# A change to a kernel

A Trainium2 kernel in raw Bass. Each change is traced through the code before it is run; then its result is given, and at the end why.

## The inputs

The reference program's inputs, by name, type and shape:

~~~text
x: float32 [32, 512, 256]
adj: int32 [32, 512, 512]
L0_gnn_W: float32 [256, 256]
L0_gnn_a: float32 [512, 1]
L1_gnn_W: float32 [256, 256]
L1_gnn_a: float32 [1, 512]
L2_gnn_w_rel1: float32 [2, 256, 256]
L2_gnn_w_root1: float32 [256, 256]
L2_gnn_b1: float32 [256]
L2_gnn_w_rel2: float32 [2, 256, 256]
L2_gnn_w_root2: float32 [256, 256]
L2_gnn_b2: float32 [256]
L3_gnn_W: float32 [256, 256]
L3_gnn_a: float32 [512, 1]
~~~

## The kernel

This version passes the check below. Parts that the changes do not touch are left out, as marked.

~~~python
from contextlib import ExitStack
import concourse.bass as bass
from concourse import mybir
F32 = mybir.dt.float32
F32R = mybir.dt.float32r
BF16 = mybir.dt.bfloat16
I32 = mybir.dt.int32
ALU = mybir.AluOpType
ACT = mybir.ActivationFunctionType
P = 128
SLOTS = 2
MASKED = -(2.0 ** 53)
SLOPE = 0.2
EPS = 1e-5
# ... lines 15 to 21 stand in the diff
        assert next(program, "over") == "over"
def build(nc, x, adj, gat_w, gat_a, conv_rel, conv_root, conv_bias, out):
    B, N, D = x.shape
    T = N // P
    K = D // P
    ROUNDS = B // SLOTS
    WS = D + 2
    DMA = 16
    ctx = ExitStack()
    with ctx:
        def sb(name, shape, dt=F32):
            return ctx.enter_context(nc.sbuf_tensor(name, shape, dt))
        def slots(name, shape, dt=F32):
            return [sb(f"{name}_{s}", shape, dt) for s in range(SLOTS)]
# ... lines 36 to 40 left out
        kind = slots("kind", [P, T, N], BF16)
        pen = slots("pen", [P, T, N], BF16)
        pen_turned = slots("pen_turned", [P, T, N], BF16)
        edge = slots("edge", [P, T, N], F32R)
        xs = slots("xs", [P, T, D])
        h = slots("h", [P, T, D])
        h_hi = slots("h_hi", [P, T, D], F32R)
        h_lo = slots("h_lo", [P, T, D], F32R)
        ht_hi = slots("ht_hi", [P, K, N], F32R)
        ht_lo = slots("ht_lo", [P, K, N], F32R)
        score = slots("score", [P, T, N])
        prob = slots("prob", [P, T, N])
        turned_prob = slots("turned_prob", [P, T, N])
        sum_hi = slots("sum_hi", [P, K, N], F32R)
        sum_lo = slots("sum_lo", [P, K, N], F32R)
        result = [score[s][:, :, D:2 * D] for s in range(SLOTS)]
        stats = slots("stats", [P, T, 6])
# ... lines 58 to 65 stand in the diff
        row_sum = slots("row_sum", [P, T])
        inv_sum = slots("inv_sum", [P, T])
        degree = slots("degree", [P, T])
        inv_degree = slots("inv_degree", [P, T])
        wg_hi = [sb(f"wg_hi_{i}", [P, K, WS], F32R) for i in range(3)]
        wg_lo = [sb(f"wg_lo_{i}", [P, K, WS], F32R) for i in range(3)]
# ... lines 72 to 75 left out
        wa = sb("wa", [P, 3, K, 2])
        ident = sb("ident", [P, P])
        ident16 = sb("ident16", [P, P], BF16)
# ... lines 79 to 89 stand in the diff
        wa_done = sem("wa_done")
        w_hi_done = sem("w_hi_done")
        weights_ready = sem("weights_ready")
        def sems_of(**events_per_graph):
            return [sems(name) for name in events_per_graph]
# ... lines 95 to 113 stand in the diff
            for i, (lh, ll, rh, rl) in enumerate(pairs):
                pe.matmul(acc, lh, rh, start=(first and i == 0), stop=False)
                pe.matmul(acc, lh, rl, start=False, stop=False)
                mm = pe.matmul(acc, ll, rh, start=False, stop=(last_stop and i == len(pairs) - 1))
            return mm
# ... lines 119 to 127 left out
        def _(sp):
# ... lines 129 to 140 left out
            for i, w in enumerate((gat_w[0], gat_w[1], gat_w[2], conv_root[0], conv_rel[0][1],
                                   conv_root[1], conv_rel[1][1])):
                sp.dma_start(raw(i), w.rearrange("(k p) o -> p k o", p=P)).then_inc(weights_in, DMA)
            for i, a in enumerate(gat_a):
                sp.dma_start(vectors[:, i, :], a.rearrange("(q a) b -> q (a b)", q=1).to_broadcast([P, 2 * D]))\
                    .then_inc(weights_in, DMA)
            for c in range(2):
                sp.dma_start(bias_raw[:, c, :], conv_bias[c].rearrange("(q d) -> q d", q=1))\
                    .then_inc(weights_in, DMA)
# ... lines 150 to 158 left out
            for s in range(SLOTS):
# ... lines 160 to 214 stand in the diff
                        pool.wait_ge(relu_ready[s], 4 * n + t + 1)
                        pool.tensor_tensor(xs[s][:, t, :], xs[s][:, t, :], score[s][:, t, 0:D], ALU.add)\
                            .then_inc(x_ready[s], 1)
                    elif what == "out" and layer == 3:
                        pool.wait_ge(elu_ready[s], 6 * n + 2 + t + 1)
                        pool.tensor_tensor(result[s][:, t, :], xs[s][:, t, :], score[s][:, t, 0:D], ALU.add)\
# ... lines 221 to 268 stand in the diff
                for what, t in BACK_STEPS[layer]:
                    e = 12 * n + 4 * g + t + 1
# ... lines 271 to 279 stand in the diff
                                       bias=neg_max[s][:, t:t + 1], accum_out=row_sum[s][:, t:t + 1])\
# ... lines 281 to 307 stand in the diff
                    act.activation(score[s][:, half, :], ps[s][:, half, :], ACT.Copy).then_inc(root_ready[s], 1)
                    yield
# ... lines 310 to 323 stand in the diff
            dve.wait_ge(w1_turned, 1)
            dve.tensor_copy(raw(W1), ps[0][:, 0:K, 0:D]).then_inc(wa_done, 1)
# ... lines 326 to 342 left out
            for hi, _, full in splits:
                dve.tensor_copy(hi, full).then_inc(w_hi_done, 1)
            dve.wait_ge(w_hi_done, len(splits))
# ... lines 346 to 368 stand in the diff
                own = 1 if layer == 3 else 0
                if layer == 0:
# ... lines 371 to 380 stand in the diff
                    dve.wait_ge(pent_ps[s], n + 1)
                    dve.wait_ge(q_ready[s], 12 * n + 4)
# ... lines 383 to 397 stand in the diff
                own = 1 if layer == 3 else 0
                penalties = pen_turned if layer == 3 else pen
                for what, t in BACK_STEPS[layer]:
# ... lines 401 to 407 stand in the diff
                                dve.wait_ge(pen_ready[s], 2 * n + g + 1)
# ... lines 409 to 415 stand in the diff
                        dve.memset(settled[:], 0.0)
                        dve.tensor_tensor_reduce(score[s][:, t, :], prob[s][:, t, :], penalties[s][:, t, :],
                                                 -1.0, -LOWEST, ALU.add, ALU.min, neg_max[s][:, t:t + 1])\
                            .then_inc(q_ready[s], 1)
                    elif what == "copy":
                        dve.wait_ge(p_ready[s], e)
                        dve.reciprocal(inv_sum[s][:, t:t + 1], row_sum[s][:, t:t + 1]).then_inc(inv_ready[s], 1)
                        if layer == 3:
                            dve.wait_ge(wh_ready[s], 3 * n + g + 1)
                            dve.wait_ge(inv_ready[s], e)
                            dve.tensor_scalar(h[s][:, t, :], h[s][:, t, :], inv_sum[s][:, t:t + 1], None, ALU.mult)\
                                .then_inc(scaled_ready[s], 1)
# ... lines 428 to 434 stand in the diff
                        y = score[s][:, t, 0:D]
# ... lines 436 to 555 stand in the diff
                            pe.wait_ge(scaled_ready[s], 4 * n + 4)
                            pe.wait_ge(p_ready[s], 12 * n + 4 * g + 4)
                        else:
                            pe.wait_ge(pt_ready[s], 8 * n + 4 * g + t + 1)
                        for j in range(T):
                            if layer == 3:
# ... lines 562 to 588 stand in the diff
                        acc = ps[s][:, half, i * D:(i + 1) * D]
                        split3(pe, acc, [(ht_hi[s][:, k, cols], ht_lo[s][:, k, cols],
# ... lines 591 to 593 left out
                        mm = pe.matmul(acc, ones_row[:], bias_lo[:, c, :], start=False, stop=True)
                    mm.then_inc(root_ps[s], 1)
# ... lines 596 to 604 stand in the diff
                                           start=(i == 0 and t == 0), stop=(i == 1 and t == T - 1))
                    mm.then_inc(agg_ps[s], 1)
# ... lines 607 to 615 stand in the diff
                        mm = split3(pe, ps[s][:, 2 + half, i * D:(i + 1) * D],
                                    [(sum_hi[s][:, k, cols], sum_lo[s][:, k, cols],
                                      wc_hi[2 * c + 1][:, k, :], wc_lo[2 * c + 1][:, k, :]) for k in range(K)])
# ... lines 619 to 626 stand in the diff
def kernel(**inputs):
# ... lines 628 to 643 left out
~~~

## The check

Each version is built for the chip and then run in the instruction-level simulator with its race detector on. The run must end, and the outputs must be finite and agree with the reference within bounds. A version can fail by a data race, a semaphore race, a deadlock, NaN or inf, wrong values, a read of memory that it has not written, or a refusal by the build. The simulator fills memory that was never written with NaN and refuses most reads of bytes that still belong to an earlier tile.

## Change 1, to the kernel above

~~~diff
--- before.py
+++ after.py
@@ -15,7 +15,7 @@
 LOWEST = -3.0e38
 GAT_OF_LAYER = {0: 0, 1: 1, 3: 2}
 def interleave(*programs):
-    turns = sorted(((i + 0.5) / steps, which) for which, (_, steps) in enumerate(programs) for i in range(steps))
+    turns = sorted((at, which) for which, (_, times) in enumerate(programs) for at in times)
     for _, which in turns:
         next(programs[which][0])
     for program, _ in programs:
@@ -58,8 +58,6 @@
         mean_var = slots("mean_var", [P, T, 2])
         var_eps = slots("var_eps", [P, T])
         rstd = slots("rstd", [P, T])
-        mean_rstd = slots("mean_rstd", [P, T])
-        neg_mean_rstd = slots("neg_mean_rstd", [P, T])
         sd = slots("sd", [P, T, 2])
         own_slope = slots("own_slope", [P, T])
         neg_max = slots("neg_max", [P, T])
@@ -79,11 +77,12 @@
         ones_row = sb("ones_row", [1, P], F32R)
         ones_col = sb("ones_col", [P, 2], F32R)
         settled = sb("settled", [P, 1])
-        eps_t = sb("eps_t", [P, T])
         half_t = sb("half_t", [P, T])
-        zero_t = sb("zero_t", [P, T])
         ps = [ctx.enter_context(nc.psum_tensor(f"ps_{s}", [P, T, 512], F32)) for s in range(SLOTS)]
         assert T == 4 and K == 2 and D == 256 and N == 512
+        BANK = (3, 0, 1, 2)
+        def other(s):
+            return turned_prob[s][:, T - 1, :]
         weights_in = sem("weights_in")
         consts = sem("consts")
         w1_turned = sem("w1_turned")
@@ -95,19 +94,21 @@
         x_in, adj_in, out_stored, kind_ready, pen_ready, edge_ready = sems_of(
             x_in=DMA, adj_in=DMA, out_stored=DMA, kind_ready=1, pen_ready=2, edge_ready=1)
         pent_ps, pent_ready, deg_ps, deg_ready, stats_ready, mv_ready = sems_of(
-            pent_ps=1, pent_ready=1, deg_ps=1, deg_ready=2, stats_ready=4, mv_ready=4)
-        ln_step, h_ready, ht_ps, hth_ready, htl_ready, wh_ps = sems_of(
-            ln_step=16, h_ready=16, ht_ps=5, hth_ready=5, htl_ready=5, wh_ps=3)
-        sd_ready, wh_ready, own_slope_ready, bc_ps, slope_ready, leaky_ready = sems_of(
-            sd_ready=3, wh_ready=3, own_slope_ready=3, bc_ps=3, slope_ready=12, leaky_ready=12)
-        q_ready, p_ready, inv_ready, scaled_ready, pt_ps, pt_ready = sems_of(
-            q_ready=12, p_ready=12, inv_ready=12, scaled_ready=4, pt_ps=8, pt_ready=8)
-        att_ps, relu_ready, elu_exp, elu_clamped, elu_ready, x_ready = sems_of(
-            att_ps=12, relu_ready=4, elu_exp=4, elu_clamped=8, elu_ready=6, x_ready=16)
-        hh_ready, hl_ready, agg_ps, agh_ready, agl_ready, root_ps = sems_of(
-            hh_ready=2, hl_ready=2, agg_ps=4, agh_ready=4, agl_ready=4, root_ps=4)
-        root_ready, rel_ps, u_ready, ce_ready, h1_ready = sems_of(
-            root_ready=4, rel_ps=4, u_ready=4, ce_ready=4, h1_ready=2)
+            pent_ps=1, pent_ready=1, deg_ps=1, deg_ready=2, stats_ready=8, mv_ready=8)
+        eps_ready, rstd_ready, xn_ready, ht_ps, hth_ready, htl_ready = sems_of(
+            eps_ready=8, rstd_ready=8, xn_ready=16, ht_ps=10, hth_ready=10, htl_ready=10)
+        sd_ps, sd_ready, own_slope_ready, other_ps, other_ready, wh_ps = sems_of(
+            sd_ps=3, sd_ready=3, own_slope_ready=3, other_ps=3, other_ready=3, wh_ps=3)
+        wh_ready, slope_ready, leaky_ready, q_ready, p_ready, inv_ready = sems_of(
+            wh_ready=3, slope_ready=12, leaky_ready=12, q_ready=12, p_ready=12, inv_ready=12)
+        scaled_ready, pt_ps, pt_ready, att_ps, relu_ready, elu_exp = sems_of(
+            scaled_ready=4, pt_ps=8, pt_ready=8, att_ps=12, relu_ready=4, elu_exp=4)
+        elu_clamped, elu_ready, x_ready, hh_ready, hl_ready, agg_ps = sems_of(
+            elu_clamped=8, elu_ready=6, x_ready=16, hh_ready=4, hl_ready=4, agg_ps=4)
+        agh_ready, agl_ready, root_ps, root_ready, rel_ps, u_ready = sems_of(
+            agh_ready=4, agl_ready=4, root_ps=4, root_ready=4, rel_ps=4, u_ready=4)
+        ce_ready, h1_ready = sems_of(
+            ce_ready=4, h1_ready=4)
         def first(n):
             return isinstance(n, int) and n == 0
         def split3(pe, acc, pairs, last_stop=True, first=True):
@@ -160,55 +161,67 @@
                 store(s, ROUNDS - 1)
             for s in range(SLOTS):
                 sp.wait_ge(out_stored[s], DMA * ROUNDS)
-        ROWS = "s0 s1 e0 s2 e1 c0 s3 e2 c1 p0 e3 c2 p1 o0 c3 p2 o1 p3 o2 o3"
-        COLUMNS = "s0 s1 e0 s2 e1 c0 s3 e2 c1 e3 c2 c3 p0 p1 o0 p2 o1 p3 o2 o3"
-        WORDS = dict(s="score", e="exp", c="copy", p="product", o="out")
-        BACK_STEPS = {layer: [(WORDS[w[0]], int(w[1])) for w in (COLUMNS if layer == 3 else ROWS).split()]
+        WORDS = dict(s="score", e="exp", c="copy", p="product", o="out", w="weights", v="values")
+        PLAN = {
+            "front": [0.0, 1.5, 3.0, 4.0, 5.0, 6.5],
+            "rows": dict(s0=0.0, s1=1.5, w0=1.6, e0=2.0, s2=3.0, e1=3.5, v0=4.0, c0=4.2, s3=4.5, e2=5.0, c1=5.5,
+                         p0=5.7, e3=6.5, c2=7.0, p1=7.2, o0=8.0, c3=8.2, p2=8.7, o1=9.5, p3=10.2, o2=11.0, o3=12.5),
+            "columns": dict(s0=0.0, s1=1.5, w0=1.6, e0=2.0, s2=3.0, e1=3.5, v0=4.0, c0=4.2, s3=4.5, e2=5.0, c1=5.5,
+                            e3=6.5, c2=6.7, c3=7.0, p0=7.5, p1=9.0, o0=9.2, p2=10.5, o1=10.7, p3=12.0, o2=12.2,
+                            o3=14.0),
+            "norm": [0.0, 1.5],
+            "conv": [0.0, 1.0, 2.0, 3.5, 5.0, 6.7, 8.5, 10.0, 11.3, 12.6],
+        }
+        LASTS = dict(front=8.0, rows=13.5, columns=15.0, norm=3.0, conv=14.0)
+        BACK_STEPS = {layer: [(WORDS[w[0]], int(w[1])) for w in PLAN["columns" if layer == 3 else "rows"]]
                       for layer in (0, 1, 3)}
-        FRONT, BACK, CONV = 5, 20, 11
-        BEHIND = 3
-        def run(eng, front, back, conv):
-            def segment(i, s, n):
-                return [(front(s, 0, n), FRONT), (back(s, 0, n), BACK), (front(s, 1, n), FRONT),
-                        (back(s, 1, n), BACK), (conv(s, 0, n), CONV), (conv(s, 1, n), CONV),
-                        (front(s, 3, n), FRONT), (back(s, 3, n), BACK)][i]
-            for i in range(8):
-                interleave(segment(i, 0, 0), *([segment(i + BEHIND - 8, 1, 0)] if i + BEHIND >= 8 else []))
+        KINDS = ["front", "rows", "front", "rows", "norm", "conv", "conv", "front", "columns"]
+        STARTS = [sum(LASTS[kind] for kind in KINDS[:i]) for i in range(len(KINDS) + 1)]
+        HALFWAY = 4
+        def times(i, offset):
+            plan = PLAN[KINDS[i]]
+            return [STARTS[i] + offset + at for at in (plan.values() if isinstance(plan, dict) else plan)]
+        def run(eng, front, back, norm, conv):
+            def segments(which, s, n, offset):
+                every = [lambda: front(s, 0, n), lambda: back(s, 0, n), lambda: front(s, 1, n),
+                         lambda: back(s, 1, n), lambda: norm(s, n), lambda: conv(s, 0, n), lambda: conv(s, 1, n),
+                         lambda: front(s, 3, n), lambda: back(s, 3, n)]
+                return [(every[i](), times(i, offset)) for i in which]
+            late, early = range(HALFWAY, len(KINDS)), range(HALFWAY)
+            whole = range(len(KINDS))
+            second = STARTS[-1] - STARTS[HALFWAY]
+            interleave(*segments(whole, 0, 0, 0), *segments(early, 1, 0, second))
             with eng.Fori(1, ROUNDS) as n:
-                for i in range(8):
-                    j = i + BEHIND
-                    interleave(segment(i, 0, n), segment(j - 8, 1, n) if j >= 8 else segment(j, 1, n - 1))
-            for j in range(BEHIND, 8):
-                interleave(segment(j, 1, ROUNDS - 1))
+                interleave(*segments(late, 1, n - 1, -STARTS[HALFWAY]), *segments(whole, 0, n, 0),
+                           *segments(early, 1, n, second))
+            interleave(*segments(late, 1, ROUNDS - 1, 0))
         @block.gpsimd
         def _(pool):
             pool.memset(ident[:], 0.0).then_inc(consts, 1)
             pool.memset(ident16[:], 0.0).then_inc(consts, 1)
             pool.memset(ones_row[:].bitcast(F32), 1.0).then_inc(consts, 1)
             pool.memset(ones_col[:].bitcast(F32), 1.0).then_inc(consts, 1)
-            pool.memset(eps_t[:], EPS).then_inc(consts, 1)
             pool.memset(half_t[:], -0.5).then_inc(consts, 1)
-            pool.memset(zero_t[:], 0.0).then_inc(consts, 1)
-            pool.wait_ge(consts, 7)
+            pool.wait_ge(consts, 5)
             for m in (ident, ident16):
                 pool.affine_select(out=m[:], in_=m[:], compare_op=ALU.not_equal, fill=1.0, base=0,
                                    pattern=[[-1, P]], channel_multiplier=1).then_inc(consts, 1)
-            def layernorm_columns(s, layer, n):
-                k = 4 * layer
-                pool.wait_ge(mv_ready[s], 4 * n + layer + 1)
-                pool.tensor_tensor(var_eps[s][:], mean_var[s][:, :, 1], eps_t[:], ALU.add).then_inc(ln_step[s], 1)
-                pool.wait_ge(ln_step[s], 16 * n + k + 1)
-                pool.tensor_tensor(rstd[s][:], var_eps[s][:], half_t[:], ALU.pow).then_inc(ln_step[s], 1)
-                pool.wait_ge(ln_step[s], 16 * n + k + 2)
-                pool.tensor_tensor(mean_rstd[s][:], mean_var[s][:, :, 0], rstd[s][:], ALU.mult)\
-                    .then_inc(ln_step[s], 1)
-                pool.wait_ge(ln_step[s], 16 * n + k + 3)
-                pool.tensor_tensor(neg_mean_rstd[s][:], zero_t[:], mean_rstd[s][:], ALU.subtract)\
-                    .then_inc(ln_step[s], 1)
+            def rstd_of(s, layer, half, n):
+                two = slice(2 * half, 2 * half + 2)
+                pool.wait_ge(eps_ready[s], 8 * n + 2 * layer + half + 1)
+                pool.tensor_tensor(rstd[s][:, two], var_eps[s][:, two], half_t[:, two], ALU.pow)\
+                    .then_inc(rstd_ready[s], 1)
             def front(s, layer, n):
-                layernorm_columns(s, layer, n)
-                for _ in range(FRONT):
-                    yield
+                rstd_of(s, layer, 0, n)
+                yield
+                rstd_of(s, layer, 1, n)
+                for _ in PLAN["front"][1:]:
+                    yield
+            def norm(s, n):
+                rstd_of(s, 2, 0, n)
+                yield
+                rstd_of(s, 2, 1, n)
+                yield
             def back(s, layer, n):
                 for what, t in BACK_STEPS[layer]:
                     if what == "out" and layer == 0:
@@ -221,48 +234,48 @@
                             .then_inc(x_ready[s], 1)
                     yield
             def conv(s, c, n):
-                if c == 0:
-                    layernorm_columns(s, 2, n)
-                pool.wait_ge(hh_ready[s], 2 * n + c + 1)
-                pool.tensor_tensor(h_lo[s][:], h[s][:], h_hi[s][:].bitcast(F32), ALU.subtract)\
-                    .then_inc(hl_ready[s], 1)
-                for _ in range(CONV - 1):
-                    yield
-                if c == 1:
-                    for half in range(2):
+                yield
+                for half in range(2):
+                    if c == 1:
+                        two = slice(2 * half, 2 * half + 2)
+                        pool.wait_ge(hh_ready[s], 4 * n + 2 * c + half + 1)
+                        pool.tensor_tensor(h_lo[s][:, two, :], h[s][:, two, :], h_hi[s][:, two, :].bitcast(F32),
+                                           ALU.subtract).then_inc(hl_ready[s], 1)
+                    yield
+                for _ in range(5):
+                    yield
+                for half in range(2):
+                    if c == 1:
                         pool.wait_ge(elu_ready[s], 6 * n + half + 1)
                         for i in range(2):
                             t = 2 * half + i
                             pool.tensor_tensor(xs[s][:, t, :], xs[s][:, t, :], prob[s][:, half, i * D:(i + 1) * D],
                                                ALU.add).then_inc(x_ready[s], 1)
-                yield
-            run(pool, front, back, conv)
+                    yield
+            run(pool, front, back, norm, conv)
         @block.scalar
         def _(act):
-            act.wait_ge(consts, 9)
-            def normalise(s, layer, n):
-                act.wait_ge(ln_step[s], 16 * n + 4 * layer + 4)
-                for t in range(T):
-                    act.activation(h[s][:, t, :], xs[s][:, t, :], ACT.Relu, scale=rstd[s][:, t:t + 1],
-                                   bias=neg_mean_rstd[s][:, t:t + 1]).then_inc(h_ready[s], 1)
-            def turned_hi(s, turn, n):
-                act.wait_ge(ht_ps[s], 5 * n + turn + 1)
-                act.activation(ht_hi[s][:], ps[s][:, 0:K, :], ACT.Copy).then_inc(hth_ready[s], 1)
+            act.wait_ge(consts, 7)
+            def turned_hi(s, turn, half, n, what):
+                nodes = slice(half * 2 * P, (half + 1) * 2 * P)
+                act.wait_ge(ht_ps[s], 10 * n + 2 * turn + half + 1)
+                act.activation(ht_hi[s][:, :, nodes], ps[s][:, 0:K, nodes], what).then_inc(hth_ready[s], 1)
             def front(s, layer, n):
                 g = GAT_OF_LAYER[layer]
                 turn = {0: 0, 1: 1, 3: 4}[layer]
-                normalise(s, layer, n)
-                yield
-                turned_hi(s, turn, n)
+                yield
+                yield
+                turned_hi(s, turn, 0, n, ACT.Relu)
+                yield
+                turned_hi(s, turn, 1, n, ACT.Relu)
+                yield
                 if layer == 0:
                     act.wait_ge(pent_ps[s], n + 1)
                     act.activation(pen_turned[s][:], ps[s][:, 2:4, :].bitcast(BF16).rearrange(
                         "p b (t i) -> p (b t) i", t=2), ACT.Copy).then_inc(pent_ready[s], 1)
                 yield
-                yield
-                act.wait_ge(sd_ready[s], 3 * n + g + 1)
-                act.activation(h[s][:], ps[s][:, :, 0:D], ACT.Copy).then_inc(wh_ready[s], 1)
-                yield
+                act.wait_ge(other_ps[s], 3 * n + g + 1)
+                act.activation(other(s), ps[s][:, 2, :], ACT.Copy).then_inc(other_ready[s], 1)
                 yield
             def back(s, layer, n):
                 g = GAT_OF_LAYER[layer]
@@ -271,9 +284,12 @@
                     if what == "score":
                         if t == 0:
                             act.wait_ge(own_slope_ready[s], 3 * n + g + 1)
-                            act.wait_ge(bc_ps[s], 3 * n + g + 1)
                         act.activation(prob[s][:, t, :], ps[s][:, 2, :], ACT.Identity, scale=SLOPE,
                                        bias=own_slope[s][:, t:t + 1]).then_inc(slope_ready[s], 1)
+                    elif what == "values":
+                        act.wait_ge(wh_ps[s], 3 * n + g + 1)
+                        act.activation(h[s][:].rearrange("p (b t) d -> p b (t d)", b=2), ps[s][:, 0:2, :], ACT.Copy)\
+                            .then_inc(wh_ready[s], 1)
                     elif what == "exp":
                         act.wait_ge(q_ready[s], e)
                         act.activation(prob[s][:, t, :], score[s][:, t, :], ACT.Exp, scale=-1.0,
@@ -281,27 +297,26 @@
                             .then_inc(p_ready[s], 1)
                     elif what == "copy" and layer != 3:
                         act.wait_ge(pt_ps[s], 8 * n + 4 * g + t + 1)
-                        act.activation(turned_prob[s][:, t, :], ps[s][:, t, :], ACT.Copy).then_inc(pt_ready[s], 1)
+                        act.activation(turned_prob[s][:, t, :], ps[s][:, BANK[t], :], ACT.Copy).then_inc(pt_ready[s], 1)
                     elif what == "out" and layer == 0:
                         act.wait_ge(inv_ready[s], e)
                         act.wait_ge(att_ps[s], e)
-                        act.activation(score[s][:, t, 0:D], ps[s][:, t, 0:D], ACT.Relu,
+                        act.activation(score[s][:, t, 0:D], ps[s][:, BANK[t], 0:D], ACT.Relu,
                                        scale=inv_sum[s][:, t:t + 1]).then_inc(relu_ready[s], 1)
                     elif what == "out" and layer == 3:
                         act.wait_ge(att_ps[s], e)
-                        act.activation(score[s][:, t, 0:D], ps[s][:, t, 0:D], ACT.Exp).then_inc(elu_exp[s], 1)
-                    yield
+                        act.activation(score[s][:, t, 0:D], ps[s][:, BANK[t], 0:D], ACT.Exp).then_inc(elu_exp[s], 1)
+                    yield
+            def norm(s, n):
+                yield
+                yield
             def conv(s, c, n):
-                if c == 0:
-                    normalise(s, 2, n)
-                    act.wait_ge(h_ready[s], 16 * n + 12)
-                else:
-                    act.wait_ge(h1_ready[s], 2 * n + 2)
-                act.activation(h_hi[s][:], h[s][:], ACT.Copy).then_inc(hh_ready[s], 1)
-                yield
-                turned_hi(s, 2 + c, n)
-                yield
-                yield
+                what = ACT.Copy if c else ACT.Relu
+                for half in range(2):
+                    two = slice(2 * half, 2 * half + 2)
+                    turned_hi(s, 2 + c, half, n, what)
+                    act.activation(h_hi[s][:, two, :], h[s][:, two, :], what).then_inc(hh_ready[s], 1)
+                    yield
                 yield
                 for half in range(2):
                     act.wait_ge(root_ps[s], 4 * n + 2 * c + half + 1)
@@ -310,14 +325,13 @@
                 for k in range(K):
                     act.wait_ge(agg_ps[s], 4 * n + 2 * c + k + 1)
                     act.activation(sum_hi[s][:, k, :], ps[s][:, 2 + k, :], ACT.Copy).then_inc(agh_ready[s], 1)
-                yield
-                yield
+                    yield
                 for half in range(2):
                     act.wait_ge(u_ready[s], 4 * n + 2 * c + half + 1)
                     act.activation(prob[s][:, half, :], score[s][:, 2 + half, :], ACT.Exp).then_inc(ce_ready[s], 1)
                     yield
                 yield
-            run(act, front, back, conv)
+            run(act, front, back, norm, conv)
         @block.vector
         def _(dve):
             dve.wait_ge(weights_in, 12 * DMA)
@@ -346,23 +360,39 @@
             for hi, lo, full in splits:
                 dve.tensor_tensor(lo, full, hi.bitcast(F32), ALU.subtract).then_inc(weights_ready, 1)
             assert len(splits) == N_SPLITS
-            def layernorm(s, layer, n):
-                if layer == 0:
-                    dve.wait_ge(x_in[s], DMA * (n + 1))
-                else:
-                    dve.wait_ge(x_ready[s], 16 * n + 4 * layer)
-                for t in range(T):
+            def statistics(s, layer, half, n):
+                for t in (2 * half, 2 * half + 1):
+                    if layer == 0:
+                        dve.wait_ge(x_in[s], DMA * (n + 1))
+                    else:
+                        dve.wait_ge(x_ready[s], 16 * n + 4 * (layer - 1) + t + 1)
                     st = dve.bn_stats(stats[s][:, t, :], xs[s][:, t, :])
                 st.then_inc(stats_ready[s], 1)
-                dve.wait_ge(stats_ready[s], 4 * n + layer + 1)
+                dve.wait_ge(stats_ready[s], 8 * n + 2 * layer + half + 1)
                 dve.memset(settled[:], 0.0)
-                for t in range(T):
+                for t in (2 * half, 2 * half + 1):
                     agg = dve.bn_aggr(mean_var[s][:, t, :], stats[s][:, t, :])
                 agg.then_inc(mv_ready[s], 1)
-            def turned_lo(s, turn, n):
-                dve.wait_ge(hth_ready[s], 5 * n + turn + 1)
-                dve.tensor_tensor(ht_lo[s][:], ps[s][:, 0:K, :], ht_hi[s][:].bitcast(F32), ALU.subtract)\
-                    .then_inc(htl_ready[s], 1)
+                two = slice(2 * half, 2 * half + 2)
+                dve.wait_ge(mv_ready[s], 8 * n + 2 * layer + half + 1)
+                dve.tensor_scalar(var_eps[s][:, two], mean_var[s][:, two, 1], EPS, None, ALU.add)\
+                    .then_inc(eps_ready[s], 1)
+            def normalised(s, layer, half, n):
+                dve.wait_ge(rstd_ready[s], 8 * n + 2 * layer + half + 1)
+                for t in (2 * half, 2 * half + 1):
+                    dve.tensor_scalar(h[s][:, t, :], xs[s][:, t, :], mean_var[s][:, t, 0:1], rstd[s][:, t:t + 1],
+                                      ALU.subtract, ALU.mult).then_inc(xn_ready[s], 1)
+            def turned_lo(s, turn, half, n, relu=True):
+                nodes = slice(half * 2 * P, (half + 1) * 2 * P)
+                dve.wait_ge(hth_ready[s], 10 * n + 2 * turn + half + 1)
+                for k in range(K):
+                    lo, full, hi = ht_lo[s][:, k, nodes], ps[s][:, k, nodes], ht_hi[s][:, k, nodes].bitcast(F32)
+                    if relu:
+                        tl = dve.scalar_tensor_tensor(out=lo, in0=full, scalar=0.0, in1=hi, op0=ALU.max,
+                                                      op1=ALU.subtract)
+                    else:
+                        tl = dve.tensor_tensor(lo, full, hi, ALU.subtract)
+                tl.then_inc(htl_ready[s], 1)
             def front(s, layer, n):
                 g = GAT_OF_LAYER[layer]
                 turn = {0: 0, 1: 1, 3: 4}[layer]
@@ -371,10 +401,20 @@
                     dve.wait_ge(adj_in[s], DMA * (n + 1))
                     dve.tensor_scalar(kind[s][:], adj_raw[s][:], 2.0, -1.0, ALU.min, ALU.max)\
                         .then_inc(kind_ready[s], 1)
+                statistics(s, layer, 0, n)
+                yield
+                statistics(s, layer, 1, n)
+                if layer == 0:
                     dve.wait_ge(kind_ready[s], n + 1)
                     dve.tensor_scalar(pen[s][:], kind[s][:], 0.0, MASKED, ALU.is_le, ALU.mult)\
                         .then_inc(pen_ready[s], 1)
-                layernorm(s, layer, n)
+                normalised(s, layer, 0, n)
+                yield
+                normalised(s, layer, 1, n)
+                yield
+                turned_lo(s, turn, 0, n)
+                yield
+                turned_lo(s, turn, 1, n)
                 if layer == 0:
                     dve.tensor_scalar(edge[s][:], kind[s][:], 1.0, None, ALU.is_equal).then_inc(edge_ready[s], 1)
                 if layer == 1:
@@ -383,15 +423,17 @@
                     dve.tensor_scalar(pen[s][:], kind[s][:], 0.0, MASKED, ALU.is_equal, ALU.mult)\
                         .then_inc(pen_ready[s], 1)
                 yield
-                turned_lo(s, turn, n)
-                yield
-                yield
-                dve.wait_ge(wh_ps[s], 3 * n + g + 1)
-                dve.tensor_copy(sd[s][:], ps[s][:, :, D:WS]).then_inc(sd_ready[s], 1)
+                dve.wait_ge(sd_ps[s], 3 * n + g + 1)
+                dve.tensor_copy(sd[s][:].rearrange("p t c -> p (t c)"), ps[s][:, 0, 0:2 * T]).then_inc(sd_ready[s], 1)
                 dve.wait_ge(sd_ready[s], 3 * n + g + 1)
                 dve.tensor_scalar(own_slope[s][:], sd[s][:, :, own], SLOPE, None, ALU.mult)\
                     .then_inc(own_slope_ready[s], 1)
-                yield
+                if layer == 1:
+                    dve.wait_ge(deg_ps[s], n + 1)
+                    dve.tensor_scalar(degree[s][:], ps[s][:, 3, 0:2 * T].rearrange("p (t two) -> p t two", two=2)[:, :, 0],
+                                      1.0, None, ALU.max).then_inc(deg_ready[s], 1)
+                    dve.wait_ge(deg_ready[s], 2 * n + 1)
+                    dve.reciprocal(inv_degree[s][:], degree[s][:]).then_inc(deg_ready[s], 1)
                 yield
             def back(s, layer, n):
                 g = GAT_OF_LAYER[layer]
@@ -401,7 +443,7 @@
                     e = 12 * n + 4 * g + t + 1
                     if what == "score":
                         if t == 0:
-                            dve.wait_ge(bc_ps[s], 3 * n + g + 1)
+                            dve.wait_ge(other_ready[s], 3 * n + g + 1)
                             if layer == 3:
                                 dve.wait_ge(pent_ready[s], n + 1)
                             else:
@@ -409,7 +451,7 @@
                             if layer == 0 and not first(n):
                                 dve.wait_ge(out_stored[s], DMA * n)
                         dve.wait_ge(slope_ready[s], e)
-                        dve.scalar_tensor_tensor(out=prob[s][:, t, :], in0=ps[s][:, 3, :],
+                        dve.scalar_tensor_tensor(out=prob[s][:, t, :], in0=other(s),
                                                  scalar=sd[s][:, t, own:own + 1], in1=prob[s][:, t, :],
                                                  op0=ALU.add, op1=ALU.max).then_inc(leaky_ready[s], 1)
                         dve.wait_ge(leaky_ready[s], e)
@@ -428,7 +470,7 @@
                     elif what == "out" and layer == 1:
                         dve.wait_ge(inv_ready[s], e)
                         dve.wait_ge(att_ps[s], e)
-                        dve.scalar_tensor_tensor(out=xs[s][:, t, :], in0=ps[s][:, t, 0:D],
+                        dve.scalar_tensor_tensor(out=xs[s][:, t, :], in0=ps[s][:, BANK[t], 0:D],
                                                  scalar=inv_sum[s][:, t:t + 1], in1=xs[s][:, t, :],
                                                  op0=ALU.mult, op1=ALU.add).then_inc(x_ready[s], 1)
                     elif what == "out" and layer == 3:
@@ -436,120 +478,143 @@
                         dve.wait_ge(elu_exp[s], 4 * n + t + 1)
                         dve.tensor_scalar(y, y, 1.0, -1.0, ALU.min, ALU.add).then_inc(elu_clamped[s], 1)
                         dve.wait_ge(elu_clamped[s], 8 * n + 4 + t + 1)
-                        dve.tensor_tensor(y, ps[s][:, t, 0:D], y, ALU.max).then_inc(elu_ready[s], 1)
-                    yield
+                        dve.tensor_tensor(y, ps[s][:, BANK[t], 0:D], y, ALU.max).then_inc(elu_ready[s], 1)
+                    yield
+            def norm(s, n):
+                statistics(s, 2, 0, n)
+                yield
+                statistics(s, 2, 1, n)
+                normalised(s, 2, 0, n)
+                normalised(s, 2, 1, n)
+                yield
             def conv(s, c, n):
-                if c == 0:
-                    layernorm(s, 2, n)
-                yield
-                if c == 0:
-                    dve.wait_ge(deg_ps[s], n + 1)
-                    dve.tensor_scalar(degree[s][:], ps[s][:, 3, 0:2 * T].rearrange("p (t two) -> p t two", two=2)[:, :, 0],
-                                      1.0, None, ALU.max).then_inc(deg_ready[s], 1)
-                turned_lo(s, 2 + c, n)
-                if c == 0:
-                    dve.wait_ge(deg_ready[s], 2 * n + 1)
-                    dve.reciprocal(inv_degree[s][:], degree[s][:]).then_inc(deg_ready[s], 1)
-                yield
-                yield
-                yield
+                yield
+                for half in range(2):
+                    turned_lo(s, 2 + c, half, n, relu=(c == 0))
+                    if c == 0:
+                        two = slice(2 * half, 2 * half + 2)
+                        dve.wait_ge(hh_ready[s], 4 * n + half + 1)
+                        dve.scalar_tensor_tensor(out=h_lo[s][:, two, :], in0=h[s][:, two, :], scalar=0.0,
+                                                 in1=h_hi[s][:, two, :].bitcast(F32), op0=ALU.max, op1=ALU.subtract)\
+                            .then_inc(hl_ready[s], 1)
+                    yield
                 yield
                 yield
                 for k in range(K):
                     dve.wait_ge(agh_ready[s], 4 * n + 2 * c + k + 1)
                     dve.tensor_tensor(sum_lo[s][:, k, :], ps[s][:, 2 + k, :], sum_hi[s][:, k, :].bitcast(F32),
                                       ALU.subtract).then_inc(agl_ready[s], 1)
-                yield
-                for half in range(2):
-                    dve.wait_ge(deg_ready[s], 2 * n + 2)
-                    dve.wait_ge(root_ready[s], 4 * n + 2 * c + half + 1)
-                    dve.wait_ge(rel_ps[s], 4 * n + 2 * c + half + 1)
-                    for i in range(2):
-                        t = 2 * half + i
-                        u = dve.scalar_tensor_tensor(
-                            out=score[s][:, 2 + half, i * D:(i + 1) * D], in0=ps[s][:, 2 + half, i * D:(i + 1) * D],
-                            scalar=inv_degree[s][:, t:t + 1], in1=score[s][:, half, i * D:(i + 1) * D],
-                            op0=ALU.mult, op1=ALU.add)
-                    u.then_inc(u_ready[s], 1)
-                    if half == 0:
-                        yield
-                yield
-                for half in range(2):
-                    y = prob[s][:, half, :]
-                    dve.wait_ge(ce_ready[s], 4 * n + 2 * c + half + 1)
-                    dve.tensor_scalar(y, y, 1.0, -1.0, ALU.min, ALU.add).then_inc(elu_clamped[s], 1)
-                    dve.wait_ge(elu_clamped[s], 8 * n + 2 * c + half + 1)
-                    if c == 0:
-                        dve.tensor_tensor(h[s][:, 2 * half:2 * half + 2, :].rearrange("p a b -> p (a b)"),
-                                          score[s][:, 2 + half, :], y, ALU.max).then_inc(h1_ready[s], 1)
-                    else:
-                        dve.tensor_tensor(y, score[s][:, 2 + half, :], y, ALU.max).then_inc(elu_ready[s], 1)
-                    yield
-            run(dve, front, back, conv)
+                    yield
+                for half in range(3):
+                    if half < 2:
+                        dve.wait_ge(root_ready[s], 4 * n + 2 * c + half + 1)
+                        dve.wait_ge(rel_ps[s], 4 * n + 2 * c + half + 1)
+                        for i in range(2):
+                            t = 2 * half + i
+                            u = dve.scalar_tensor_tensor(
+                                out=score[s][:, 2 + half, i * D:(i + 1) * D],
+                                in0=ps[s][:, 2 + half, i * D:(i + 1) * D], scalar=inv_degree[s][:, t:t + 1],
+                                in1=score[s][:, half, i * D:(i + 1) * D], op0=ALU.mult, op1=ALU.add)
+                        u.then_inc(u_ready[s], 1)
+                    if half > 0:
+                        b = half - 1
+                        y = prob[s][:, b, :]
+                        dve.wait_ge(ce_ready[s], 4 * n + 2 * c + b + 1)
+                        dve.tensor_scalar(y, y, 1.0, -1.0, ALU.min, ALU.add).then_inc(elu_clamped[s], 1)
+                        dve.wait_ge(elu_clamped[s], 8 * n + 2 * c + b + 1)
+                        if c == 0:
+                            for i in range(2):
+                                dve.tensor_tensor(h[s][:, 2 * b + i, :], score[s][:, 2 + b, i * D:(i + 1) * D],
+                                                  y[:, i * D:(i + 1) * D], ALU.max).then_inc(h1_ready[s], 1)
+                        else:
+                            dve.tensor_tensor(y, score[s][:, 2 + b, :], y, ALU.max).then_inc(elu_ready[s], 1)
+                    yield
+            run(dve, front, back, norm, conv)
         @block.tensor
         def _(pe):
-            pe.wait_ge(consts, 9)
+            pe.wait_ge(consts, 7)
             pe.wait_ge(weights_in, 12 * DMA)
             for k in range(K):
                 for o in range(K):
                     mm = pe.transpose(ps[0][:, k, o * P:(o + 1) * P], raw(W1_RAW)[:, o, k * P:(k + 1) * P], ident[:])
             mm.then_inc(w1_turned, 1)
             pe.wait_ge(weights_ready, N_SPLITS)
-            def turn_h(s, turn, n, ready, event):
-                for t in range(T):
-                    if ready == "h_ready":
-                        pe.wait_ge(h_ready[s], 16 * n + event + t)
-                    elif t == 0:
-                        pe.wait_ge(h1_ready[s], 2 * n + 2)
+            def turn_h(s, turn, half, n):
+                for t in (2 * half, 2 * half + 1):
+                    if turn == 3:
+                        pe.wait_ge(h1_ready[s], 4 * n + t + 1)
+                    else:
+                        pe.wait_ge(xn_ready[s], 16 * n + 4 * {0: 0, 1: 1, 2: 2, 4: 3}[turn] + t + 1)
                     for k in range(K):
                         mm = pe.transpose(ps[s][:, k, t * P:(t + 1) * P], h[s][:, t, k * P:(k + 1) * P], ident[:])
                 mm.then_inc(ht_ps[s], 1)
             def front(s, layer, n):
                 g = GAT_OF_LAYER[layer]
                 turn = {0: 0, 1: 1, 3: 4}[layer]
-                other = 0 if layer == 3 else 1
+                if layer == 0 and not first(n):
+                    pe.wait_ge(x_ready[s], 16 * n)
+                if layer == 1:
+                    pe.wait_ge(edge_ready[s], n + 1)
+                    pe.wait_ge(x_ready[s], 16 * n + 1)
+                    for j in range(T):
+                        for i in range(T):
+                            mm = pe.matmul(ps[s][:, 3, 2 * j:2 * j + 2], edge[s][:, i, j * P:(j + 1) * P],
+                                           ones_col[:], start=(i == 0), stop=(i == T - 1))
+                    mm.then_inc(deg_ps[s], 1)
+                yield
                 if layer == 0:
                     pe.wait_ge(pen_ready[s], 2 * n + 1)
-                    if not first(n):
-                        pe.wait_ge(x_ready[s], 16 * n)
                     turned = ps[s][:, 2:4, :].bitcast(BF16).rearrange("p b (t i) -> p (b t) i", t=2)
                     for j in range(T):
                         for i in range(T):
                             mm = pe.transpose(turned[:, j, i * P:(i + 1) * P], pen[s][:, i, j * P:(j + 1) * P], ident16[:])
                     mm.then_inc(pent_ps[s], 1)
-                turn_h(s, turn, n, "h_ready", 4 * layer + 1)
-                yield
-                yield
-                pe.wait_ge(hth_ready[s], 5 * n + turn + 1)
-                pe.wait_ge(htl_ready[s], 5 * n + turn + 1)
+                yield
+                turn_h(s, turn, 0, n)
+                yield
+                turn_h(s, turn, 1, n)
+                yield
+                for half in range(2):
+                    pe.wait_ge(hth_ready[s], 10 * n + 2 * turn + 2)
+                    pe.wait_ge(htl_ready[s], 10 * n + 2 * turn + 2)
+                    for t in (2 * half, 2 * half + 1):
+                        c = slice(t * P, (t + 1) * P)
+                        mm = split3(pe, ps[s][:, 0, 2 * t:2 * t + 2],
+                                    [(ht_hi[s][:, k, c], ht_lo[s][:, k, c], wg_hi[g][:, k, D:WS], wg_lo[g][:, k, D:WS])
+                                     for k in range(K)])
+                mm.then_inc(sd_ps[s], 1)
                 if layer == 0:
                     pe.wait_ge(pent_ready[s], n + 1)
-                for t in range(T):
-                    c = slice(t * P, (t + 1) * P)
-                    mm = split3(pe, ps[s][:, t, 0:WS],
-                                [(ht_hi[s][:, k, c], ht_lo[s][:, k, c], wg_hi[g][:, k, :], wg_lo[g][:, k, :])
-                                 for k in range(K)])
-                mm.then_inc(wh_ps[s], 1)
-                yield
-                yield
-                pe.wait_ge(sd_ready[s], 3 * n + g + 1)
-                pe.wait_ge(wh_ready[s], 3 * n + g + 1)
-                for bank in (2, 3):
-                    for t in range(T):
-                        mm = pe.transpose(ps[s][:, bank, t * P:(t + 1) * P],
-                                          sd[s][:, t, other:other + 1].to_broadcast([P, P]), ident[:])
-                mm.then_inc(bc_ps[s], 1)
+                c = D if layer == 3 else D + 1
+                mm = split3(pe, ps[s][:, 2, :],
+                            [(wg_hi[g][:, k, c:c + 1].to_broadcast([P, P]), wg_lo[g][:, k, c:c + 1].to_broadcast([P, P]),
+                              ht_hi[s][:, k, :], ht_lo[s][:, k, :]) for k in range(K)])
+                mm.then_inc(other_ps[s], 1)
+                yield
                 yield
             def back(s, layer, n):
                 g = GAT_OF_LAYER[layer]
                 for what, t in BACK_STEPS[layer]:
                     e = 12 * n + 4 * g + t + 1
-                    if what == "exp" and layer != 3:
-                        if t >= 2:
-                            pe.wait_ge(q_ready[s], 12 * n + 4 * g + 4)
+                    if what == "weights":
+                        pe.wait_ge(sd_ready[s], 3 * n + g + 1)
+                        for i in range(T):
+                            c = slice(i * P, (i + 1) * P)
+                            mm = split3(pe, ps[s][:, i // 2, (i % 2) * D:(i % 2 + 1) * D],
+                                        [(ht_hi[s][:, k, c], ht_lo[s][:, k, c], wg_hi[g][:, k, 0:D], wg_lo[g][:, k, 0:D])
+                                         for k in range(K)])
+                        mm.then_inc(wh_ps[s], 1)
+                    elif what == "exp" and layer != 3:
+                        if t == 0 and layer == 1:
+                            pe.wait_ge(deg_ready[s], 2 * n + 1)
+                        if t == 1:
+                            pe.wait_ge(wh_ready[s], 3 * n + g + 1)
+                        if t == 3:
+                            pe.wait_ge(slope_ready[s], 12 * n + 4 * g + 4)
                         pe.wait_ge(p_ready[s], e)
                         for j in range(T):
-                            mm = pe.transpose(ps[s][:, t, j * P:(j + 1) * P], prob[s][:, t, j * P:(j + 1) * P], ident[:])
+                            mm = pe.transpose(ps[s][:, BANK[t], j * P:(j + 1) * P], prob[s][:, t, j * P:(j + 1) * P],
+                                              ident[:])
                         mm.then_inc(pt_ps[s], 1)
                     elif what == "product":
                         if layer == 3:
@@ -562,27 +627,21 @@
                                 weights = prob[s][:, j, t * P:(t + 1) * P]
                             else:
                                 weights = turned_prob[s][:, t, j * P:(j + 1) * P]
-                            mm = pe.matmul(ps[s][:, t, 0:D], weights, h[s][:, j, :], start=(j == 0), stop=(j == T - 1))
+                            mm = pe.matmul(ps[s][:, BANK[t], 0:D], weights, h[s][:, j, :], start=(j == 0),
+                                           stop=(j == T - 1))
                         mm.then_inc(att_ps[s], 1)
                     yield
+            def norm(s, n):
+                yield
+                yield
             def conv(s, c, n):
-                if c == 0:
-                    turn_h(s, 2, n, "h_ready", 9)
-                    pe.wait_ge(edge_ready[s], n + 1)
-                    pe.wait_ge(x_ready[s], 16 * n + 8)
-                    for j in range(T):
-                        for i in range(T):
-                            mm = pe.matmul(ps[s][:, 3, 2 * j:2 * j + 2], edge[s][:, i, j * P:(j + 1) * P],
-                                           ones_col[:], start=(i == 0), stop=(i == T - 1))
-                    mm.then_inc(deg_ps[s], 1)
-                else:
-                    turn_h(s, 3, n, "h1_ready", 2)
-                yield
-                yield
-                for half in range(2):
-                    if half == 0:
-                        pe.wait_ge(hth_ready[s], 5 * n + 3 + c)
-                        pe.wait_ge(htl_ready[s], 5 * n + 3 + c)
+                turn_h(s, 2 + c, 0, n)
+                yield
+                turn_h(s, 2 + c, 1, n)
+                yield
+                for half in range(2):
+                    pe.wait_ge(hth_ready[s], 10 * n + 2 * (2 + c) + 2)
+                    pe.wait_ge(htl_ready[s], 10 * n + 2 * (2 + c) + 2)
                     for i in range(2):
                         t = 2 * half + i
                         cols = slice(t * P, (t + 1) * P)
@@ -596,9 +655,8 @@
                     yield
                 for k in range(K):
                     if k == 0:
-                        pe.wait_ge(hh_ready[s], 2 * n + c + 1)
-                        pe.wait_ge(hl_ready[s], 2 * n + c + 1)
-                        pe.wait_ge(deg_ready[s], 2 * n + 1)
+                        pe.wait_ge(hh_ready[s], 4 * n + 2 * c + 2)
+                        pe.wait_ge(hl_ready[s], 4 * n + 2 * c + 2)
                     for i, part in enumerate((h_hi, h_lo)):
                         for t in range(T):
                             mm = pe.matmul(ps[s][:, 2 + k, :], part[s][:, t, k * P:(k + 1) * P], edge[s][:, t, :],
@@ -607,9 +665,8 @@
                     yield
                 yield
                 for half in range(2):
-                    if half == 0:
-                        pe.wait_ge(agh_ready[s], 4 * n + 2 * c + 2)
-                        pe.wait_ge(agl_ready[s], 4 * n + 2 * c + 2)
+                    pe.wait_ge(agh_ready[s], 4 * n + 2 * c + 2)
+                    pe.wait_ge(agl_ready[s], 4 * n + 2 * c + 2)
                     for i in range(2):
                         t = 2 * half + i
                         cols = slice(t * P, (t + 1) * P)
@@ -619,8 +676,7 @@
                     mm.then_inc(rel_ps[s], 1)
                     yield
                 yield
-                yield
-            run(pe, front, back, conv)
+            run(pe, front, back, norm, conv)
 N_SPLITS = 11
 _INS = ["x", "adj", "L0_gnn_W", "L0_gnn_a", "L1_gnn_W", "L1_gnn_a", "L2_gnn_w_rel1", "L2_gnn_w_root1",
         "L2_gnn_b1", "L2_gnn_w_rel2", "L2_gnn_w_root2", "L2_gnn_b2", "L3_gnn_W", "L3_gnn_a"]
~~~

### Trace

1. The diff, in order.
 - `interleave` takes explicit times.
 - `mean_rstd`, `neg_mean_rstd`, `eps_t` and `zero_t` go. `BANK = (3, 0, 1, 2)` and `other(s)` (row 3 of `turned_prob`) come.
 - Semaphores are renamed and recounted.
 - `PLAN`, `STARTS` and `run` are new, with a `norm` segment and 22-step `back`.
 - Of the layernorm columns Pool computes only `rstd`, by halves.
 - ACT: `turned_hi` by halves on banks 0 and 1, `other` copy from bank 2, `values` copy from banks 0 and 1.
 - DVE: statistics, `normalised` and `turned_lo` by halves; `degree` moves to front 1.
 - PE: `turn_h` by halves, scores into bank 0 columns 0:8, broadcast scores into bank 2, values in `weights`, `BANK[t]` for attention, degree matmuls in front 1.

2. Do the generators have as many yields as times? Front needs 6: pool 1+5, ACT 6, DVE 6, PE 6. Norm needs 2: all give 2. Conv needs 10: pool 1+2+5+2; ACT 2+1+2+2+2+1; DVE 1+2+2+2+3; PE 2+2+2+1+2+1. Back has 22 keys in both plans, increasing in time. The final `"over"` assertion holds.

3. Are the counts right? `stats_ready`, `eps_ready` and `rstd_ready` use `8*n + 2*layer + half + 1`: 1 and 2 for layer 0, 7 and 8 for layer 3, then 9. `xn_ready` reaches 16 per graph. `ht_ps` is `10*n + 2*turn + half + 1`, ending at 10. `hh_ready` and `hl_ready` give 4 (c = 0 on DVE, c = 1 on pool). `h1_ready` has four increments, all in c = 0. `consts` has 5 memsets and 2 selects, so 7. All agree.

4. Can the order deadlock? In rows, PE at `e1` waits for `wh_ready`, which ACT gives at `v0`, after its own `e1`. ACT's `e1` waits for `q_ready`, made by DVE scores from `other_ready` and `slope_ready`, without that PE step. ACT's `c0` follows `v0`, and its `pt_ps` comes from PE `e0`. In conv, `agl_ready` comes at DVE step 6 and PE needs it at 7; DVE step 8 issues the second `u` before the first ELU. No cycle appears, and the two slots follow one common time order.

5. Is `other(s)` overwritten early? ACT writes `turned_prob[3]` for `c3` after `pt_ps` t = 3, which follows `p_ready` t = 3, hence all four leaky operations. The last product reads row 3 before PE raises the next `other_ps`. Closed both ways.

6. Can front 1 overwrite attention results? `turn_h` half 0 touches banks 0 and 1, where t = 1 and t = 2 sat. `xn_ready` needs `rstd_ready`, and pool reaches `rstd_of` only after its out t = 3 has waited for `relu_ready`. All four ACT reads are then over. The degree group in bank 3 waits for `x_ready` at `16*n + 1`, after t = 0 was read. PE's `e0` in layer 1 waits for `deg_ready` at `2*n + 1` before reusing bank 3; `e3` waits for all four `slope_ready` before bank 2.

7. Conv 0 to conv 1: half 0 of turn 3 writes banks 0 and 1, the latter holding root half 1. The first `h1_ready` comes in loop trip `half == 1`, after `root_ready` for half 1 was waited for. That closes it.

8. The values path: `sd` is copied from bank 0 columns 0:8 and PE's `weights` waits for `sd_ready`. Each bank takes two completed 256-column groups; the second start clears bits, not data. The ACT view `p (b t) d -> p b (t d)` matches. In layer 3 the product waits for `scaled_ready`, behind `wh_ready`.

9. New operands: `scalar_tensor_tensor` in `turned_lo` has one PSUM input, `in0`, and `in1` in SBUF. The two pointer scalars in `normalised` are both fp32. `h` is left unclipped, but Relu on ACT and `ALU.max` on DVE give the same high part and remainder. `inv_degree` lost its wait before conv, but many DVE increments and waits lie between the reciprocal and its use.

10. Is anything unordered inside one PSUM bank? Turned features put k in banks 0 and 1, with nodes 0..255 in columns 0..255 and the rest in 256..511. PE raises `ht_ps` after half 0, then runs half 1: `mm = pe.transpose(ps[s][:, k, t * P:(t + 1) * P], ...)` with t = 2, 3. Its only wait is `xn_ready` at `+ t + 1`, or `h1_ready` in turn 3; neither depends on `hth_ready`. Meanwhile ACT, released by `ht_ps` at `10*n + 2*turn + 1`, reads `ps[s][:, 0:K, nodes]`, columns 0..255 of those banks.

11. Concrete trip, n = 0, turn 2: DVE's `norm` issues all four `normalised` tiles before conv. `xn_ready` reaches 12, PE writes half 0, `ht_ps` becomes 5, and PE goes on to columns 256..511 with `xn_ready >= 11` and `>= 12` possibly met already. ACT reads 512 elements per partition from banks 0 and 1 at that moment. Columns are disjoint, but bank and quadrants are the same. The Trainium skill's PSUM page states that a TensorE write and a ScalarE access in one bank and quadrant collide even at disjoint columns, and asks for guarding by bank.

12. A second pair: DVE `turned_lo` half 0 waits for `hth_ready` at `2*turn + 1` and reads banks 0 and 1, while ACT's half 1 waits only for `ht_ps` at `2*turn + 2` and reads the same banks. PE half 1 can also meet that DVE read. The same skill page counts read against read of two engines as a collision. The earlier code turned all four tiles before one `ht_ps` and let DVE follow ACT's whole read. Root, aggregate and relation stages still alternate banks.

13. Weighing: counts, step order, SBUF reuse and byte-level PSUM reuse close. What stays open is the split turn: PE half 1 against ACT half 0 in banks 0 and 1, met in the first front or certainly near in conv 0. By bytes these are disjoint, so a pass remains possible if only bytes are compared; by bank nothing orders them. The forecast is a PSUM bank conflict.

Verdict before the run: it fails with a data race (chance of passing: 49 in 100).

### Result

The version failed with a data race.

~~~text
PsumBankConflict: PSUM bank conflict (core 0): Activation READ(ps_0) and the earlier PE WRITE(ps_0) both use PSUM bank 0, partitions 0-31, and nothing orders them: the earlier instruction is PE instruction #27 and engine Activation is only synchronized with PE instructions through #24.
Prior Instruction I-2706 :  PE Matmult wait:S[xn_ready_0]>=4 out=[dt.float32@ps_0_set+384:[[2048, 128], [1, 128]]] in=[dt.float32@ident_set:[[128, 128], [1, 128]], dt.float32@h_0_set+768:[[1024, 128], [1, 128]]] start_tensor_calc=True stop_tensor_calc=True is_transpose=True tile_size=(128, 128) tile_position=(0, 0) 
Current Instruction I-396 : ACT Activation wait:S[ht_ps_0]>=1 out=[dt.float32r@ht_hi_0_set:[[1024, 128], [512, 2], [1, 256]]] in=[dt.float32@ps_0_set:[[2048, 128], [512, 2], [1, 256]], 0, 1, 0] func=ActivationFunctionType.Relu  update:S[hth_ready_0]++1
~~~

## Trying a fix

Steps 10 and 11 found it: PE I-2706 writes `ps_0` at column 384 (half 1) of bank 0, while Activation I-396 waits only for `ht_ps_0` >= 1 and reads half 0 there. Step 12's ACT and DVE pair has the same layout fault. Giving each half its own bank separates both pairs and keeps the split.

~~~diff
--- before.py
+++ after.py
@@ -260,5 +260,6 @@
                 nodes = slice(half * 2 * P, (half + 1) * 2 * P)
                 act.wait_ge(ht_ps[s], 10 * n + 2 * turn + half + 1)
-                act.activation(ht_hi[s][:, :, nodes], ps[s][:, 0:K, nodes], what).then_inc(hth_ready[s], 1)
+                act.activation(ht_hi[s][:, :, nodes], ps[s][:, half, :].rearrange("p (k i) -> p k i", k=K),
+                               what).then_inc(hth_ready[s], 1)
             def front(s, layer, n):
                 g = GAT_OF_LAYER[layer]
@@ -387,5 +388,6 @@
                 dve.wait_ge(hth_ready[s], 10 * n + 2 * turn + half + 1)
                 for k in range(K):
-                    lo, full, hi = ht_lo[s][:, k, nodes], ps[s][:, k, nodes], ht_hi[s][:, k, nodes].bitcast(F32)
+                    lo, hi = ht_lo[s][:, k, nodes], ht_hi[s][:, k, nodes].bitcast(F32)
+                    full = ps[s][:, half, k * 2 * P:(k + 1) * 2 * P]
                     if relu:
                         tl = dve.scalar_tensor_tensor(out=lo, in0=full, scalar=0.0, in1=hi, op0=ALU.max,
@@ -547,5 +549,6 @@
                         pe.wait_ge(xn_ready[s], 16 * n + 4 * {0: 0, 1: 1, 2: 2, 4: 3}[turn] + t + 1)
                     for k in range(K):
-                        mm = pe.transpose(ps[s][:, k, t * P:(t + 1) * P], h[s][:, t, k * P:(k + 1) * P], ident[:])
+                        at = (2 * k + t - 2 * half) * P
+                        mm = pe.transpose(ps[s][:, half, at:at + P], h[s][:, t, k * P:(k + 1) * P], ident[:])
                 mm.then_inc(ht_ps[s], 1)
             def front(s, layer, n):
~~~

Half 0 lives in bank 0 and half 1 in bank 1, so PE's second half meets no reader of the first, and DVE follows ACT within each bank. Two feature blocks of 256 nodes fill 512 columns exactly. Scores and root matmuls already wait for both halves of `hth_ready` and `htl_ready`. Counts stay as they are. The remaining risk is a second fault hidden behind this one, such as the dropped wait for `inv_degree` or a reused buffer in the new schedule. Chance of passing: 77 in 100.

The patched version passed the check.

The run confirms that no bank conflict is left in the simulator; the patched version was not run on a chip. The patch cures the fault: `turn_h`, `turned_hi` and `turned_lo` all place half 0 in bank 0 and half 1 in bank 1. It adds no wait, keeps the overlap of the halves and gives up no part of the change. The three edits were tested together, so none is proven alone.

## Why change 1 failed

The Trainium skill's PSUM page gives the rule: two engines on one bank and quadrant collide even at disjoint columns. Before the change all four tiles were turned before one `ht_ps`, and DVE waited for ACT's whole read through `hth_ready`, so the three engines took turns on banks 0 and 1. A chip would be harmed when the accesses overlap in time: `PSUM_COLLISION`, with wrong data read. That was not run.

The trace in hindsight. The forecast of a PSUM bank conflict was right; steps 10 and 11 decided it. The run met the pair in turn 0, before the turn 2 trip that step 11 worked. It settles step 13's doubt whether only bytes are compared: banks are.

Step 3 is false in one detail: "`hh_ready` and `hl_ready` give 4 (c = 0 on DVE, c = 1 on pool)". ACT makes all four `hh_ready` increments; only `hl_ready` comes from DVE for c = 0 and Pool for c = 1. The count of 4 holds for both.

Step 12's pairs, DVE half 0 against ACT or PE half 1, were not reported. The patched version lacks them, since the two halves lie in different banks. The wait for `inv_degree` that step 9 weighed stayed out, and the patched version passed without it.

To carry over. When a PSUM stage is split so that two different engines may work on its parts at the same time, reads against reads included, check that the parts lie in different banks or different quadrants, or that a wait orders the accesses, since disjoint columns of one bank and quadrant do not help.
